# A change to a kernel

A Trainium2 kernel in Tile for eight cores. Each change is traced through the code before it is run; then its result is given, and at the end why.

## The inputs

From the reference program:

~~~python
kernel_name = 'mk_recurrent_d1_jaxref_r4_c8fdad'
~~~

The reference program's inputs, by name, type and shape, before any split over the cores:

~~~text
L0_attn_x: bfloat16 [4, 1024, 256]
L0_attn_w_qkv: bfloat16 [768, 256]
L0_attn_w_out: bfloat16 [256, 256]
L0_ffn_wqkv: bfloat16 [2, 256, 1536]
L0_ffn_q_scale: bfloat16 [2, 64]
L0_ffn_k_scale: bfloat16 [2, 64]
L0_ffn_wo: bfloat16 [2, 512, 256]
L0_ffn_ln_g: bfloat16 [2, 256]
L0_ffn_ln_b: bfloat16 [2, 256]
L0_ffn_w1: bfloat16 [2, 256, 1364]
L0_ffn_b1: bfloat16 [2, 1364]
L0_ffn_w2: bfloat16 [2, 682, 256]
L0_ffn_b2: bfloat16 [2, 256]
~~~

## The kernel

This version passes the check below.

~~~python
import numpy as np
import ml_dtypes
from concourse import mybir
import concourse.bass as bass
from contextlib import ExitStack
BF = mybir.dt.bfloat16
F32 = mybir.dt.float32
H16 = mybir.dt.float16
A = mybir.AluOpType
F = mybir.ActivationFunctionType
HID = 682
NEG = -1e20
CH = [(0, 128), (128, 128), (256, 128), (384, 128), (512, 128), (640, 42)]
def input_shard_spec():
    return {"L0_attn_x": (("core_a", "core_b"), None, None)}
def _pack(c, dt):
    off, o, parts = {}, 0, []
    for k, v in c.items():
        off[k] = (o, v.shape[1])
        parts.append(v)
        o += v.shape[1]
    return np.concatenate(parts, 1).astype(dt), off
def _consts():
    p = np.arange(128)
    col = np.arange(128)
    c = {"ident": np.eye(128)}
    perm = np.zeros((128, 256))
    for sw in range(2):
        for hh in range(2):
            for cc in range(4):
                for s in range(2):
                    for f in range(8):
                        perm[hh * 64 + cc * 16 + s * 8 + f, sw * 128 + hh * 64 + (s ^ sw) * 32 + cc * 8 + f] = 1.0
    c["perm"] = perm
    c["rep"] = (p[:, None] == col[None, :] % 32) * 1.0
    for qk in range(2):
        for hg in range(2):
            c[f"ssq{qk}{hg}"] = (col[None, :] // 8 == 8 * qk + 4 * hg + p[:, None] // 32) * 1.0
            c[f"bc{qk}{hg}"] = (p[:, None] == 8 * (8 * qk + 4 * hg + col[None, :] // 32)) * 1.0
    early = c
    c = {}
    for k in range(4):
        g = np.zeros((128, 135))
        b = np.zeros((128, 128))
        w = np.zeros((128, 128))
        for cc in range(4):
            g[32 * cc + 16, 8 * (4 * k + cc) + 7] = 1.0
            b[8 * (4 * k + cc):8 * (4 * k + cc) + 8, 32 * cc:32 * cc + 16] = 1.0
            hl = (cc % 2) * 4 + 2 * (k % 2) + cc // 2
            for d in range(16):
                w[hl * 16 + d, 32 * cc + d] = 1.0
        c[f"gden{k}"] = g
        c[f"gbc{k}"] = b
        if k < 2:
            c[f"wpad{k}"] = w
    for kd in range(2):
        m = np.full((128, 256), -1.0 / 256)
        m[p, kd * 128 + p] += 1.0
        c[f"cen{kd}"] = m
    c["oct"] = (p[:, None] % 8 == np.arange(256)[None, :] // 32) * 1.0
    c["ones256"] = np.full((128, 128), 1.0 / 256)
    late = c
    t = np.arange(-128, 512)
    f = p % 32
    inv = 1.0 / 10000.0 ** (2.0 * f / 64)
    ang = t[None, :] * inv[:, None]
    base = (2.0 * f + 0.4 * 64) / (1.4 * 64)
    sc = base[:, None] ** ((t[None, :] - 192) / 64.0)
    tl = {"lqc": (8.0 * np.cos(ang) * sc)[:, 128:], "lqs": (8.0 * np.sin(ang) * sc)[:, 128:],
          "lkc": np.cos(ang) / sc, "lks": np.sin(ang) / sc}
    f8 = p % 8
    inv8 = 1.0 / 10000.0 ** (f8 / 8.0)
    sg = np.where((p // 32) % 2 == 1, 1.0, -1.0)
    def tab(t):
        ang = t[None, :] * inv8[:, None]
        return [np.cos(ang), sg[:, None] * np.sin(ang)]
    gtab, sm = [], []
    for h in range(2):
        gtab.append(np.concatenate(tab(np.arange(512)) + tab(np.arange(-512, 0) if h else np.arange(512, 1024)), 1))
        gm = (((p % 32) // 8)[:, None] == np.arange(4)[None, :]) * 1.0
        one = lambda v: np.full((128, 1), v)
        sm.append(np.concatenate([one(float(h)), gm, one(1e-5), one(-30.0), one(15 * np.log(2.0)), one(-15.0),
                                  one(15 * np.log(2.0) + np.log(16.0)), one(0.0), np.zeros((128, 5))], 1))
    bf = ml_dtypes.bfloat16
    j, i = p[:, None], col[None, :]
    prev, own = np.where(i <= j, 0.0, NEG), np.where(i >= j, 0.0, NEG)
    none = np.full((128, 128), NEG)
    safe = {"mask": np.concatenate([prev, own, prev, own], 1), "maskq": np.concatenate([prev.T, own.T], 1)}
    sh = [np.concatenate([prev if h else none, own, prev, own, prev.T if h else none, own.T], 1) for h in range(2)]
    return (_pack(safe, bf), np.concatenate(sh, 0).astype(bf), _pack(early, bf), _pack(late, bf), _pack(tl, np.float16), np.concatenate(gtab, 0).astype(np.float16),
            np.concatenate(sm, 0).astype(np.float32))
def kernel(tc, ins, outs):
    nc = tc.nc
    class Ordered:
        def __init__(self, eng):
            self.eng = eng
        def __getattr__(self, name):
            f = getattr(self.eng, name)
            def call(*a, **k):
                r = f(*a, **k)
                tc.keep_in_program_order(r)
                return r
            return call
    V, S, G, T = Ordered(nc.vector), Ordered(nc.scalar), Ordered(nc.gpsimd), Ordered(nc.tensor)
    (safe_c, soff), safe_h, (early, eoff), (late, loff), (tl, toff), gtab, sm = _consts()
    safe_d = nc.inline_tensor(safe_c, name="csafe")
    safeh_d = nc.inline_tensor(safe_h, name="csafeh")
    early_d = nc.inline_tensor(early, name="cearly")
    late_d = nc.inline_tensor(late, name="clate")
    tl_d = nc.inline_tensor(tl, name="ctab")
    gt_d = nc.inline_tensor(gtab, name="cgtab")
    sm_d = nc.inline_tensor(sm, name="csmall")
    x = ins["L0_attn_x"][0]
    out = outs[0].rearrange("b l d -> (b l) d")
    groups = [list(range(8))]
    pid = nc.partition_id()
    half = pid % 2
    vpid = nc.vector.partition_id()
    slot = (vpid // 2) * 2
    def run(safe, flag):
        es = ExitStack()
        sb = es.enter_context(tc.sbuf_pool(name="sb", bufs=1))
        wk = es.enter_context(tc.sbuf_pool(name="wk", bufs=2)); w0 = es.enter_context(tc.sbuf_pool(name="w0", bufs=1))
        pp = es.enter_context(tc.sbuf_pool(name="pp", bufs=4))
        p4 = es.enter_context(tc.sbuf_pool(name="p4", bufs=4))
        gk = es.enter_context(tc.sbuf_pool(name="gk", bufs=1 if safe else 2))
        pS = es.enter_context(tc.psum_pool(name="pS", bufs=2))
        pA = es.enter_context(tc.psum_pool(name="pA", bufs=1))
        pM = es.enter_context(tc.psum_pool(name="pM", bufs=3))
        def mm(name="mm", shape=(128, 512), dt=F32):
            return pM.tile(list(shape), dt, name=name, tag="mm")
        S.preload_act_table_set("natural_log_exp_and_others")
        es.enter_context(nc.allow_non_contiguous_dma("tiny parameter vectors"))
        ld = nc.sync.dma_start
        xt = sb.tile([128, 8, 256], BF, name="xt")
        ld(out=xt[:, 4:8, :], in_=x[bass.ds(half * 512, 512), :].rearrange("(a p) d -> p a d", p=128))
        ld(out=xt[:, 0:4, :], in_=x[bass.ds(512 - half * 512, 512), :].rearrange("(a p) d -> p a d", p=128))
        sm_t = sb.tile([128, 16], F32, name="smt")
        ld(out=sm_t[:], in_=sm_d[bass.ds(half * 128, 128), :])
        ce = sb.tile([128, early.shape[1]], BF, name="ce")
        ld(out=ce[:], in_=early_d[:, :])
        wqkv, wvl, wo, w1, w2 = [], [], [], [], []
        def load_qkv(l):
            t = p4.tile([128, 2, 1024], BF, name=f"wqkr{l}", tag="k4")
            ld(out=t[:], in_=ins["L0_ffn_wqkv"][l].rearrange("(k p) e -> p k e", p=128)[:, :, 0:1024])
            wqkv.append(t)
            t = sb.tile([128, 2, 512], BF, name=f"wv{l}")
            ld(out=t[:], in_=ins["L0_ffn_wqkv"][l].rearrange("(k p) e -> p k e", p=128)[:, :, 1024:1536])
            wvl.append(t)
        def load_ffn(l):
            t = sb.tile([128, 4, 256], BF, name=f"wo{l}")
            ld(out=t[:], in_=ins["L0_ffn_wo"][l].rearrange("(k p) e -> p k e", p=128))
            wo.append(t)
            t = sb.tile([128, 2, 2 * HID], BF, name=f"w1{l}")
            ld(out=t[:], in_=ins["L0_ffn_w1"][l].rearrange("(k p) e -> p k e", p=128))
            w1.append(t)
            t = sb.tile([128, 6, 256], BF, name=f"w2{l}")
            ld(out=t[:, 0:5, :], in_=ins["L0_ffn_w2"][l][0:640].rearrange("(k p) e -> p k e", p=128))
            ld(out=t[0:42, 5, :], in_=ins["L0_ffn_w2"][l][640:682])
            w2.append(t)
        load_qkv(0)
        qs32 = sb.tile([32, 2, 2, 2], BF, name="qs32")
        ld(out=qs32[:, 0], in_=ins["L0_ffn_q_scale"].rearrange("l (s f) -> f l s", f=32))
        ld(out=qs32[:, 1], in_=ins["L0_ffn_k_scale"].rearrange("l (s f) -> f l s", f=32))
        ct = sb.tile([128, tl.shape[1]], H16, name="ct")
        ld(out=ct[:], in_=tl_d[:, :])
        wg = ins["L0_attn_w_qkv"]
        wst = p4.tile([128, 6, 256], BF, name="wst", tag="k4")
        ld(out=wst[:], in_=wg.rearrange("(a p) d -> p a d", p=128))
        gt_t = sb.tile([128, 2048], H16, name="gtt", tag="gs")
        ld(out=gt_t[:], in_=gt_d[bass.ds(half * 128, 128), :])
        cl_t = sb.tile([128, late.shape[1]], BF, name="clt")
        ld(out=cl_t[:], in_=late_d[:, :])
        load_ffn(0)
        lgb = sb.tile([128, 2, 2, 2], BF, name="lgb")
        ld(out=lgb[:, 0], in_=ins["L0_ffn_ln_g"].rearrange("l (k p) -> p l k", p=128))
        ld(out=lgb[:, 1], in_=ins["L0_ffn_ln_b"].rearrange("l (k p) -> p l k", p=128))
        b1t = sb.tile([128, 4, 6], BF, name="b1t")
        b1v = ins["L0_ffn_b1"].rearrange("l (a h) -> (l a) h", a=2)
        for a in range(4):
            ld(out=b1t[:, a, 0:5], in_=b1v[a, 0:640].rearrange("(k p) -> p k", p=128))
        ld(out=b1t[0:42, :, 5], in_=b1v[:, 640:682].rearrange("a p -> p a"))
        b2t = sb.tile([128, 2, 2], BF, name="b2t")
        ld(out=b2t[:], in_=ins["L0_ffn_b2"].rearrange("l (k p) -> p l k", p=128))
        load_qkv(1)
        load_ffn(1)
        wos = sb.tile([128, 2, 256], BF, name="wos")
        ld(out=wos[:], in_=ins["L0_attn_w_out"].rearrange("(a p) d -> p a d", p=128))
        b2r = sb.tile([1, 256], BF, name="b2r")
        ld(out=b2r[:], in_=ins["L0_ffn_b2"][1:2, :])
        hflag = sm_t[:, 0:1]
        czero = sm_t[:, 10:11]
        eps, cg, cln, cl, clk = (sm_t[:, k:k + 1] for k in (5, 6, 7, 8, 9))
        if safe:
            sc_t = sb.tile([128, safe_c.shape[1]], BF, name="sct")
            ld(out=sc_t[:], in_=safe_d[:, :])
            sh_t = sb.tile([128, 768], BF, name="sht")
            ld(out=sh_t[:], in_=safeh_d[bass.ds(half * 128, 128), :])
        def C(n):
            for tt, of in ((ce, eoff), (cl_t, loff), (ct, toff)) + (((sc_t, soff),) if safe else ()):
                if n in of:
                    o, w = of[n]
                    return tt[:, o:o + w]
        ident = C("ident")
        wqkp = []
        def permute_qk(l, engs):
            t = sb.tile([128, 2, 2, 4, 128], BF, name=f"wqkp{l}", tag="wqkp")
            for qk in range(2):
                for kd in range(2):
                    for s in range(2):
                        engs[qk].tensor_copy(t[:, kd, qk].rearrange("p (hg s) (c f) -> p s hg c f", s=2, f=32)[:, s],
                                             wqkv[l][:, kd, qk * 512:qk * 512 + 512].rearrange("p (hg c s f) -> p s hg c f", c=4, s=2, f=32)[:, s])
            wqkp.append(t)
        def warm(n):
            t = mm("warm")
            for _ in range(n):
                T.matmul(t[:], ident, ce[:, 0:512], start=True, stop=True)
        def ecopy(eng, out_, in_):
            if eng is S:
                S.activation(out_, in_, F.Copy)
            else:
                eng.tensor_copy(out_, in_)
        st = sb.tile([128, 8, 6], F32, name="st")
        mv = sb.tile([128, 8, 2], F32, name="mv")
        rs = sb.tile([128, 8], F32, name="rs")
        xn = p4.tile([128, 8, 256], H16, name="xn", tag="k4")
        xnT = sb.tile([128, 2, 1024], H16, name="xnT", tag="xg")
        identh = sb.tile([128, 128], H16, name="identh")
        vt = sb.tile([128, 5, 8, 66], H16, name="vt")
        gV = sb.tile([128, 8, 16, 32], H16, name="gV")
        G.memset(vt[:, 1:5, :, 64:66], 1.0)
        G.tensor_copy(vt[:, 0, :, 64:66], hflag.unsqueeze(1).to_broadcast([128, 8, 2]))
        XF0 = sb.tile([128, 2, 642], H16, name="XF0", tag="XF")
        def norm_stats(hb):
            for a in range(4 * hb, 4 * hb + 4):
                V.bn_stats(st[:, a, :], xt[:, a, :])
                V.bn_aggr(mv[:, a, :], st[:, a, :])
            sl = slice(4 * hb, 4 * hb + 4)
            S.activation(rs[:, sl], mv[:, sl, 1], F.Ln, bias=eps)
            S.activation(rs[:, sl], rs[:, sl], F.Exp, scale=-0.5)
        def norm_apply(hb):
            for a in range(4 * hb, 4 * hb + 4):
                V.tensor_scalar(out=xn[:, a, :], in0=xt[:, a, :], scalar1=mv[:, a, 0:1], scalar2=rs[:, a:a + 1],
                                op0=A.subtract, op1=A.mult)
        def norm_turn(hb):
            for kd in range(2):
                pt = mm("xtp", (128, 512), H16)
                for a in range(4):
                    T.transpose(pt[:, a * 128:a * 128 + 128], xn[:, 4 * hb + a, kd * 128:kd * 128 + 128], identh[:])
                if hb:
                    V.tensor_copy(XF0[:, kd, 129:641], pt[:])
                else:
                    V.tensor_scalar(out=XF0[:, kd, 0:129], in0=pt[:, 383:512], scalar1=hflag, scalar2=None, op0=A.mult)
                S.activation(xnT[:, kd, 512 * hb:512 * hb + 512], pt[:], F.Copy)
        warm(10)
        V.tensor_copy(identh[:], ident)
        norm_stats(1)
        norm_apply(1)
        permute_qk(0, (G, V))
        norm_turn(1)
        norm_stats(0)
        rp = mm("repp", (128, 8))
        T.matmul(rp[:], C("rep")[0:32], qs32[:].rearrange("p a b c -> p (a b c)"), start=True, stop=True)
        qskf = sb.tile([128, 2, 2, 2], F32, name="qskf")
        V.tensor_copy(qskf[:].rearrange("p a b c -> p (a b c)"), rp[:])
        qskn = sb.tile([128, 2, 2, 2], F32, name="qskn")
        V.tensor_scalar(out=qskn[:], in0=qskf[:], scalar1=-1.0, scalar2=None, op0=A.mult)
        tabs_l = {}
        def prep(l, qk):
            cn, sn, w_ = (("lqc", "lqs", 512), ("lkc", "lks", 640))[qk]
            tb = sb.tile([128, 4, w_], H16, name=f"tab{l}{qk}", tag=f"tab{qk}")
            s1, s2, n2 = qskf[:, qk, l, 0:1], qskf[:, qk, l, 1:2], qskn[:, qk, l, 1:2]
            for k, (src, sc) in enumerate(((cn, s1), (cn, s2), (sn, s1), (sn, n2))):
                V.tensor_scalar(out=tb[:, k, :], in0=C(src), scalar1=sc, scalar2=None, op0=A.mult)
            tabs_l[l, qk] = tb
        lgf = sb.tile([128, 2, 2, 2], F32, name="lgf")
        b2f = sb.tile([128, 2, 2], F32, name="b2f")
        b1f = sb.tile([128, 4, 6], F32, name="b1f")
        def small():
            G.tensor_copy(lgf[:], lgb[:])
            G.tensor_copy(b2f[:], b2t[:])
            G.tensor_copy(b1f[:, :, 0:5], b1t[:, :, 0:5])
            G.tensor_copy(b1f[0:42, :, 5:6], b1t[0:42, :, 5:6])
        def exchange(src, n, name):
            ev = p4.tile([128, 8, n], H16, name=f"ev{name}", tag="k4") if n > 64 else sb.tile([128, 8, n], H16, name=f"ev{name}")
            with tc.collective(replica_groups=groups, shared_outs=[ev[:]], sems=1) as cc:
                (recv,) = cc.sems
                cc.remote_dma_broadcast_einops(ev[:], src, remote_sem=recv, repeat="R p f -> S p R f")
                cc.wait_inc(recv, 16, acquire=[ev[:]])
            return ev
        gQ = sb.tile([128, 2, 4, 512], H16, name="gQ")
        gK = sb.tile([128, 2, 1024], H16, name="gK")
        wqT = sb.tile([128, 2, 2, 2, 2, 128], BF, name="wqT")
        wvT = sb.tile([128, 2, 256], BF, name="wvT")
        def gproj(th, ch, qk):
            tabs = [gt_t[:, (2 * (1 - th) + k) * 512:(2 * (1 - th) + k) * 512 + 512] for k in range(2)]
            eng = G if qk and not ch and not th else V
            ts = []
            for sw in range(2):
                p = mm("gp2")
                for kd in range(2):
                    T.matmul(p[:], wqT[:, kd, qk, ch, sw, :], xnT[:, kd, 512 * th:512 * th + 512], start=(kd == 0), stop=(kd == 1))
                r = gk.tile([128, 512], H16, name=f"gr{sw}")
                ecopy(S, r[:], p[:])
                t = gk.tile([128, 512], H16, name=f"gt{sw}")
                eng.tensor_tensor(out=t[:], in0=r[:], in1=tabs[sw], op=A.mult)
                ts.append(t)
            if qk:
                eng.tensor_tensor(out=gK[:, ch, 512 * th:512 * th + 512], in0=ts[0][:], in1=ts[1][:], op=A.add)
            else:
                t = gk.tile([128, 512], H16, name="gq", tag="gr0")
                V.tensor_tensor(out=t[:], in0=ts[0][:], in1=ts[1][:], op=A.add)
                def masks(cs, eng):
                    for c in cs:
                        eng.tensor_scalar(out=gQ[:, ch, c, :], in0=t[:], scalar1=sm_t[:, 1 + c:2 + c], scalar2=None, op0=A.mult)
                masks((0, 1) if ch == 0 else range(4), G)
                return lambda: masks((2, 3), V)
        def gval(a):
            p = mm("gv")
            for b in range(2):
                for kd in range(2):
                    T.matmul(p[:, b * 256:b * 256 + 256], xnT[:, kd, (a + b) * 128:(a + b) * 128 + 128], wvT[:, kd, :], start=(kd == 0), stop=(kd == 1))
            ecopy(S, gV[:, a:a + 2, :, 0:16], p[:].rearrange("p (b h d) -> p b h d", b=2, d=16))
        def wq_prep(kd):
            for qk in (1, 0):
                pt = mm("wqp")
                for ch in range(2):
                    T.matmul(pt[:, ch * 256:ch * 256 + 256], wst[:, 2 * qk + ch, kd * 128:kd * 128 + 128], C("perm"), start=True, stop=True)
                ecopy(S, wqT[:, kd, qk].rearrange("p a b c -> p (a b c)"), pt[:])
            pt = mm("wvp", (128, 256), BF)
            for a in range(2):
                T.transpose(pt[:, a * 128:a * 128 + 128], wst[:, 4 + a, kd * 128:kd * 128 + 128], ident)
            ecopy(S, wvT[:, kd, :], pt[:])
        late_w = sb.tile([128, 1536], BF, name="late_w")
        woN = late_w[:, 0:512].rearrange("p (a b) -> p a b", a=2)
        woT = late_w[:, 512:1536].rearrange("p (a b) -> p a b", a=4)
        gOn = sb.tile([128, 4, 512], H16, name="gOn")
        dens = sb.tile([128, 128], F32, name="dens")
        def wo_turn():
            pt = mm("woT", (128, 2, 256), BF)
            for ch in range(2):
                for a in range(2):
                    T.transpose(pt[:, ch, a * 128:a * 128 + 128], wos[:, a, ch * 128:ch * 128 + 128], ident)
            V.tensor_copy(woN, pt[:])
        def wo_spread():
            for ch in range(2):
                pt = mm("woP")
                for g in range(2):
                    T.matmul(pt[:, g * 256:g * 256 + 256], C(f"wpad{g}"), woN[:, ch, :], start=True, stop=True)
                V.tensor_copy(woT[:, 2 * ch:2 * ch + 2, :].rearrange("p a b -> p (a b)"), pt[:])
        if safe:
            nident = sb.tile([128, 16], BF, name="nident")
            V.tensor_scalar(out=nident[:], in0=ident[:, 0:16], scalar1=-1.0, scalar2=None, op0=A.mult)
        def transpose_max(mx, n):
            mT = (sb if n == 16 else w0).tile([128, 512], BF, name=f"mT{n}")
            V.memset(mT[:], 0.0)
            p = mm("mTp", (n, 512), BF)
            for b in range(4):
                T.transpose(p[:, b * 128:b * 128 + 128], mx[:, b, :], ident)
            V.tensor_copy(mT[0:n], p[:])
            return mT
        def pick(h):
            return nident[:, h:h + 1].to_broadcast([128, 128])
        def global_max():
            bg(len(pieces))
            mx = w0.tile([128, 4, 16], BF, name="gmx")
            for ch in range(2):
                for hh in range(2):
                    rows = slice(64 * hh, 64 * hh + 64)
                    for c in range(4):
                        for b in range(4):
                            p = pS.tile([128, 2, 512], F32, name="gmp", tag="S")
                            for k in range(2):
                                T.matmul(p[:, k, :], gQ[rows, ch, c, b * 128:b * 128 + 128], gK[rows, ch, 512 * k:512 * k + 512], start=True, stop=True)
                            h = ch * 8 + hh * 4 + c
                            V.tensor_reduce(out=mx[:, b, h:h + 1], in_=p[:].rearrange("p a b -> p (a b)"), op=A.max, axis=mybir.AxisListType.X)
            return transpose_max(mx, 16)
        def gstream():
            units = [(qh, g, m) for qh in range(2) for g in range(4) for m in (4, 5, 6, 7, 0, 1, 2, 3)]
            avs, done, posts = {}, [], []
            def post_a(qh, g, gO):
                dn = mm("gdn", (128, 32))
                for j in range(8):
                    T.matmul(dn[:], C(f"gden{g}")[:, 7 - j:135 - j], gO[:, 32 * j:32 * j + 32], start=(j == 0), stop=(j == 7))
                r = slice(32 * g, 32 * g + 32)
                rd = dens[r, 32 * qh:32 * qh + 32]
                V.reciprocal(rd, dn[r])
                grb = gk.tile([128, 8, 32], BF, name="grb")
                V.tensor_tensor(out=grb[r], in0=C("oct").rearrange("p (j t) -> p j t", j=8)[r], in1=rd.unsqueeze(1).to_broadcast([32, 8, 32]), op=A.mult)
                posts.append(lambda: post_b(qh, g, gO, grb))
            def post_b(qh, g, gO, grb):
                r = slice(32 * g, 32 * g + 32)
                bp = mm("gbp", (128, 256))
                T.matmul(bp[:], C(f"gbc{g}")[r], grb[r].rearrange("p j t -> p (j t)"), start=True, stop=True, tile_position=(32 * g, 0))
                V.tensor_tensor(out=gOn[:, g, 256 * qh:256 * qh + 256], in0=gO[:], in1=bp[:], op=A.mult)
            def finish(k):
                for _ in range(k):
                    (qh, g, m), P = done.pop(0)
                    if m == 4:
                        avs[qh, g] = pA.tile([128, 256], F32, name="gav", tag="gav")
                    av = avs[qh, g]
                    for pos in range(4):
                        cc, hh = pos // 2, pos % 2
                        head = (g // 2) * 8 + hh * 4 + 2 * (g % 2) + cc
                        T.matmul(av[32 * pos:32 * pos + 32, :], gV[:, m, head, :], P[:, hh, cc, :], start=(m == 4), stop=(m == 3), tile_position=(0, 32 * pos))
                    if m == 3:
                        gO = gk.tile([128, 256], BF, name="gO")
                        V.tensor_copy(gO[:], av[:])
                        posts.append(lambda qh=qh, g=g, gO=gO: post_a(qh, g, gO))
            gmT = global_max() if safe else None
            for n, (qh, g, m) in enumerate(units):
                ch = g // 2
                sps = pS.tile([128, 2, 2, 256], F32, name="gSp", tag="S")
                for cc in range(2):
                    for hh in range(2):
                        rows = slice(64 * hh, 64 * hh + 64)
                        T.matmul(sps[:, hh, cc, :], gK[rows, ch, m * 128:m * 128 + 128], gQ[rows, ch, 2 * (g % 2) + cc, 256 * qh:256 * qh + 256], start=True, stop=not safe)
                        if safe:
                            T.matmul(sps[:, hh, cc, :], pick(ch * 8 + hh * 4 + 2 * (g % 2) + cc), gmT[:, 256 * qh:256 * qh + 256], start=False, stop=True)
                P = pp.tile([128, 2, 2, 256], BF, name="gP", tag="gP")
                S.activation(P[:], sps[:], F.Exp, scale=0.25, bias=czero if safe else cg)
                done.append(((qh, g, m), P))
                if n % 2:
                    if posts:
                        posts.pop(0)()
                    if n > 1:
                        finish(2)
                yield len(units) - 1 - n
            finish(2)
            yield -1
            while posts:
                posts.pop(0)()
        stream = gstream()
        def fill(n):
            for _ in range(n):
                next(stream, None)
        def layer(l, XF, halo, plan):
            def wcol(qk, hg, s):
                return lambda kd: wqkp[l][:, kd, qk, 2 * hg + s, :]
            e1 = S if l == 0 else V
            qr = w0.tile([128, 4, 512], H16, name="qr", tag="tA")
            kr = w0.tile([128, 4, 640], H16, name="kr", tag="tB")
            q2 = w0.tile([128, 4, 512], BF, name="q2", tag="tC")
            k2 = w0.tile([128, 4, 640], BF, name="k2", tag="tE")
            def proj(qk):
                for ci in range(4):
                    p = mm("qp")
                    w = wcol(qk, ci // 2, ci % 2)
                    T.matmul(p[:], w(0), XF[:, 0, 129:641], start=True, stop=False)
                    T.matmul(p[:, 1:512], w(1), XF[:, 1, 129:640], start=False, stop=True)
                    if qk:
                        ecopy(V if ci == 2 else S, kr[:, ci, 128:640], p[:])
                        (G if ci < 1 else V).tensor_tensor(out=k2[:, ci, 128:640], in0=kr[:, ci, 128:640], in1=kr[:, ci, 128:640], op=A.mult)
                    else:
                        ecopy(V if ci == 2 else S, qr[:, ci, :], p[:])
                        V.tensor_tensor(out=q2[:, ci, :], in0=qr[:, ci, :], in1=qr[:, ci, :], op=A.mult)
            def vproj(b, eng):
                p = mm("vp")
                for kd in range(2):
                    T.matmul(p[:], XF[:, kd, 1 - kd + 128 * b:129 - kd + 128 * b], wvl[l][:, kd, :], start=(kd == 0), stop=(kd == 1))
                ecopy(eng, vt[:, b, :, 0:64], p[:].rearrange("p (h d) -> p h d", d=64))
            proj(1)
            bg(plan.get("bg0", 0))
            if l == 0:
                prep(0, 1)
            fill(plan.get("proj", 0))
            halo(XF)
            ph = mm("khp")
            pc = mm("c0p", (128, 8))
            for ci in range(4):
                w = wcol(1, ci // 2, ci % 2)
                for kd in range(2):
                    T.matmul(ph[:, ci * 128:ci * 128 + 128], w(kd), XF[:, kd, 1 - kd:129 - kd], start=(kd == 0), stop=(kd == 1))
            for n in range(8):
                w = wcol(n // 4, n % 4 // 2, n % 2)
                for kd in range(2):
                    T.matmul(pc[:, n:n + 1], w(kd), XF[:, kd, 129 - kd:130 - kd], start=(kd == 0), stop=(kd == 1))
            ecopy(S, kr[:, :, 0:128], ph[:].rearrange("p (c t) -> p c t", c=4))
            cz = w0.tile([128, 8], F32, name="c0")
            V.tensor_copy(cz[:], pc[:])
            V.tensor_copy(kr[:, :, 128], cz[:, 4:8])
            V.tensor_tensor(out=k2[:, :, 0:129], in0=kr[:, :, 0:129], in1=kr[:, :, 0:129], op=A.mult)
            proj(0)
            V.tensor_copy(qr[:, :, 0], cz[:, 0:4])
            V.tensor_tensor(out=q2[:, :, 0], in0=qr[:, :, 0], in1=qr[:, :, 0], op=A.mult)
            if l == 0:
                prep(0, 0)
            sq = w0.tile([128, 640], F32, name="sq", tag="f3")
            rq = w0.tile([128, 640], BF, name="rq")
            fill(plan.get("proj0", 0))
            sp = mm("ssqp")
            for n, (qk, ci) in enumerate([(1, c) for c in range(4)] + [(0, c) for c in range(4)]):
                T.matmul(sp[:], C(f"ssq{qk}{ci // 2}"), k2[:, ci, 128:640] if qk else q2[:, ci, :], start=(n == 0), stop=(n == 7))
            V.tensor_scalar(out=sq[:, 128:640], in0=sp[:], scalar1=1e-24, scalar2=None, op0=A.max)
            sp2 = mm("ssqh", (128, 128))
            for ci in range(4):
                T.matmul(sp2[:], C(f"ssq1{ci // 2}"), k2[:, ci, 0:128], start=(ci == 0), stop=(ci == 3))
            V.tensor_scalar(out=sq[:, 0:128], in0=sp2[:], scalar1=1e-24, scalar2=None, op0=A.max)
            fill(plan.get("proj1", 0))
            if l:
                for b in (2, 3, 4):
                    vproj(b, V)
            S.activation(sq[:], sq[:], F.Ln, scale=2.0 ** 30)
            S.activation(rq[:], sq[:], F.Exp, scale=-0.5, bias=cln)
            if l == 0:
                rest = gproj(1, 0, 0)
            Q = w0.tile([128, 4, 512], H16, name="Q", tag="tQ")
            K = w0.tile([128, 4, 640], H16, name="K", tag="tK")
            def spread(hg):
                bs = wk.tile([128, 1152], BF, name="bs")
                for n, (c0, c1, d0, c) in enumerate(((128, 640, 128, f"bc1{hg}"), (0, 128, 0, f"bc1{hg}"), (128, 640, 640, f"bc0{hg}"))):
                    bk = mm("rkb", (128, c1 - c0))
                    T.matmul(bk[:], C(c), rq[:, c0:c1], start=True, stop=True)
                    ecopy(S, bs[:, d0:d0 + c1 - c0], bk[:])
                return bs
            def rope(hg, bs):
                kn = w0.tile([128, 2, 640], H16, name="kn")
                qn = w0.tile([128, 2, 512], H16, name="qn")
                two = lambda ap, w: ap.unsqueeze(1).to_broadcast([128, 2, w])
                V.tensor_tensor(out=kn[:], in0=kr[:, 2 * hg:2 * hg + 2, :], in1=two(bs[:, 0:640], 640), op=A.mult)
                t1 = w0.tile([128, 2, 640], H16, name="t3")
                t2 = w0.tile([128, 2, 640], H16, name="t4")
                V.tensor_tensor(out=t1[:], in0=kn[:], in1=tabs_l[l, 1][:, 0:2, :], op=A.mult)
                V.tensor_tensor(out=t2[:], in0=kn[:], in1=tabs_l[l, 1][:, 2:4, :], op=A.mult)
                for s in range(2):
                    (V if hg else G).tensor_tensor(out=K[:, 2 * hg + s, :], in0=t1[:, s, :], in1=t2[:, 1 - s, :], op=A.add)
                V.tensor_tensor(out=qn[:], in0=qr[:, 2 * hg:2 * hg + 2, :], in1=two(bs[:, 640:1152], 512), op=A.mult)
                t1 = w0.tile([128, 2, 512], H16, name="t5")
                t2 = w0.tile([128, 2, 512], H16, name="t6")
                V.tensor_tensor(out=t1[:], in0=qn[:], in1=tabs_l[l, 0][:, 0:2, :], op=A.mult)
                V.tensor_tensor(out=t2[:], in0=qn[:], in1=tabs_l[l, 0][:, 2:4, :], op=A.mult)
                for s in range(2):
                    V.tensor_tensor(out=Q[:, 2 * hg + s, :], in0=t1[:, s, :], in1=t2[:, 1 - s, :], op=A.add)
            On = w0.tile([128, 4, 512], H16, name="On", tag="tC")
            rdl = dens[:, 64 + 32 * l:96 + 32 * l].rearrange("p (s n) -> p s n", n=4)
            ots = {}
            def local_max(hg):
                mx = w0.tile([128, 4, 4], BF, name="lmx")
                for c in range(4):
                    rows = slice(32 * c, 32 * c + 32)
                    for b in range(4):
                        p = mm("lmp", (128, 256))
                        T.matmul(p[:], ident, sh_t[:, 512:768] if b == 0 else C("maskq"), start=True, stop=False)
                        for s in range(2):
                            T.matmul(p[:], Q[rows, 2 * hg + s, b * 128:b * 128 + 128], K[rows, 2 * hg + s, b * 128:b * 128 + 256], start=False, stop=(s == 1))
                        V.tensor_reduce(out=mx[:, b, c:c + 1], in_=p[:], op=A.max, axis=mybir.AxisListType.X)
                return transpose_max(mx, 4)
            lm = {}
            def scores(hg, qh):
                sps = [pS.tile([128, 2, 4, 128], F32, name="Sp", tag="S") for _ in range(2)]
                if safe:
                    lm[hg] = local_max(hg)
                    for c in range(4):
                        T.matmul(sps[c // 2][:, c % 2].rearrange("p a b -> p (a b)"), ident, sh_t[:, 0:512] if qh == 0 else C("mask"), start=True, stop=False)
                for kb, o, n, c0 in ((2 * qh, 0, 1, 0), (2 * qh + 1, 1, 2, 0), (2 * qh + 2, 3, 1, 1)):
                    for s in range(2):
                        for c in range(4):
                            rows = slice(32 * c, 32 * c + 32)
                            q0 = 256 * qh + 128 * c0
                            T.matmul(sps[c // 2][:, c % 2, o:o + n, :], K[rows, 2 * hg + s, kb * 128:kb * 128 + 128],
                                     Q[rows, 2 * hg + s, q0:q0 + 128 * n], start=(s == 0 and not safe), stop=(s == 1 and not safe))
                if safe:
                    for c in range(4):
                        pk = pick(c)
                        for o, b in ((0, 0), (1, 0), (2, 1), (3, 1)):
                            T.matmul(sps[c // 2][:, c % 2, o, :], pk, lm[hg][:, (2 * qh + b) * 128:(2 * qh + b) * 128 + 128], start=False, stop=(o == 3))
                Ps = []
                for sp in sps:
                    P = pp.tile([128, 2, 4, 128], BF, name="P", tag="P")
                    S.activation(P[:], sp[:], F.Exp, bias=czero if safe else cl)
                    Pv = P[:].rearrange("p e (a o) i -> p e a o i", o=2)
                    for o, sg in ((0, -1), (1, 1)):
                        G.affine_select(out=Pv[:, :, :, o, :], in_=Pv[:, :, :, o, :], pattern=[[0, 2], [0, 2], [sg, 128]], base=0,
                                        channel_multiplier=-sg, compare_op=A.is_ge, fill=0.0)
                    Ps.append(P)
                return Ps
            def values(pr, qh, P):
                ot = mm("ot", (128, 2, 2, 65))
                for e in range(2):
                    h = 2 * pr + e
                    for qb in range(2):
                        for i in range(2):
                            T.matmul(ot[:, qb, e, :], P[:, e, 2 * qb + i, :], vt[:, 2 * qh + qb + i, h, 0:65], start=(i == 0), stop=(i == 1))
                rd = rdl[:, 2 * pr + qh, :].rearrange("p (a b) -> p a b", a=2)
                V.reciprocal(rd, ot[:, :, :, 64])
                on = wk.tile([128, 2, 2, 64], H16, name="on")
                V.tensor_tensor(out=on[:], in0=ot[:, :, :, 0:64], in1=rd.unsqueeze(3).to_broadcast([128, 2, 2, 64]), op=A.mult)
                return on
            def turn(hg, qh, ons):
                for k, on in enumerate(ons):
                    oT = mm("oT", (128, 256), H16)
                    for qb in range(2):
                        T.transpose(oT[:, qb * 128:qb * 128 + 128], on[:, qb].rearrange("p a b -> p (a b)"), identh[:])
                    V.tensor_copy(On[:, 2 * hg + k, 256 * qh:256 * qh + 256], oT[:])
            XA = w0.tile([128, 2, 514], H16, name="XA")
            hcn = w0.tile([128, 2, 2, 512], H16, name="hcn", tag="tE")
            hc, hn = hcn[:, 0], hcn[:, 1]
            def out_half(qh):
                c0 = 256 * qh
                p = mm("wop", (128, 2, 256))
                for o in range(2):
                    for pr in range(4):
                        T.matmul(p[:, o, :], wo[l][:, pr, o * 128:o * 128 + 128], On[:, pr, c0:c0 + 256], start=(pr == 0), stop=(pr == 3))
                V.tensor_tensor(out=XA[:, :, 1 + c0:257 + c0], in0=p[:], in1=XF[:, :, 129 + c0:385 + c0], op=A.add)
            def ln_a(qh):
                c0, c1 = ((0, 257), (257, 512))[qh]
                n = c1 - c0
                hv = hc[:, :, c0:c1]
                for o in range(2):
                    p = mm("cp", (128, n))
                    for kd in range(2):
                        T.matmul(p[:], C(f"cen{kd}")[:, o * 128:o * 128 + 128], XA[:, kd, 1 - kd + c0:1 - kd + c1], start=(kd == 0), stop=(kd == 1))
                    ecopy((V, S)[o], hv[:, o, :], p[:])
                h2 = wk.tile([128, 2, n], BF, name="h2", tag="t1")
                V.tensor_tensor(out=h2[:], in0=hv, in1=hv, op=A.mult)
                return c0, c1, n, hv, h2
            def ln_b(c0, c1, n, hv, h2):
                p = mm("varp", (128, n))
                for o in range(2):
                    T.matmul(p[:], C("ones256"), h2[:, o, :], start=(o == 0), stop=(o == 1))
                lv = wk.tile([128, n], F32, name="lv", tag="t2")
                rst = wk.tile([128, n], H16, name="rst", tag="rst")
                S.activation(lv[:], p[:], F.Ln, bias=eps)
                S.activation(rst[:], lv[:], F.Exp, scale=-0.5)
                nv = hn[:, :, c0:c1]
                V.tensor_tensor(out=nv, in0=hv, in1=rst[:].unsqueeze(1).to_broadcast([128, 2, n]), op=A.mult)
                for o in range(2):
                    V.tensor_scalar(out=nv[:, o, :], in0=nv[:, o, :], scalar1=lgf[:, 0, l, o:o + 1], scalar2=lgf[:, 1, l, o:o + 1],
                                    op0=A.mult, op1=A.add)
            bss = [spread(0)]
            rope(0, bss[0])
            if l == 0:
                rest()
            bss.append(spread(1))
            fill(plan.get("norm", 0))
            bg(plan.get("bg1", 0))
            for b in ((1, 0) if l else (4, 3)):
                vproj(b, S)
            fill(plan.get("rope", 0))
            steps = [(0, 1), (1, 1), (0, 0), (1, 0)]
            Ps = {0: scores(*steps[0])}
            rope(1, bss[1])
            if l == 0:
                fill(2)
                for b in (2, 1, 0):
                    vproj(b, S)
                bg(2)
                fill(2)
                bg(1)
            fill(plan.get("att0", 0))
            ons = {}
            for i in range(1, 5):
                if i < 4:
                    Ps[i] = scores(*steps[i])
                if i >= 2:
                    turn(*steps[i - 2], ons.pop(i - 2))
                hg, qh = steps[i - 1]
                ons[i - 1] = [values(2 * hg + k, qh, P) for k, P in enumerate(Ps.pop(i - 1))]
                if l == 0 and i in (1, 2):
                    prep(1, 2 - i)
                if l == 1 and i < 3:
                    (wo_turn, wo_spread)[i - 1]()
                if i == 3:
                    out_half(1)
                    ev = exchange(XA[:, 1, 505:513], 8, f"a{l}")
                    if l == 0:
                        bg(1)
                        small()
                if i < 4:
                    fill(plan.get("att", 0))
                if i == 1:
                    bg(plan.get("bg3", 0))
            fill(plan.get("att4", 0))
            la = ln_a(1)
            turn(*steps[3], ons.pop(3))
            fill(plan.get("ln0", 0))
            if l == 0:
                permute_qk(1, (G, G))
            out_half(0)
            ln_b(*la)
            fill(plan.get("ln1", 0))
            V.tensor_scalar(out=XA[:, 1, 0:1], in0=ev[:, bass.ds(slot, 1), 7], scalar1=hflag, scalar2=None, op0=A.mult)
            la = ln_a(0)
            fill(plan.get("ln", 0))
            ln_b(*la)
            S.preload_act_table_set("gelu_and_others")
            warm(6)
            ht = w0.tile([128, 6, 512], BF, name="ht", tag="tB")
            gl = w0.tile([128, 6, 512], BF, name="gl", tag="tK")
            def gate(c2):
                pg = pS.tile([128, 2, 512], F32, name="pg", tag="S")
                for ci in (2 * c2, 2 * c2 + 1):
                    c0, cw = CH[ci]
                    for kd in range(2):
                        T.matmul(pg[0:cw, ci % 2, :], w1[l][:, kd, HID + c0:HID + c0 + cw], hn[:, kd, :], start=(kd == 0), stop=(kd == 1))
                for ci in (2 * c2, 2 * c2 + 1):
                    cw = CH[ci][1]
                    S.activation(gl[0:cw, ci, :], pg[0:cw, ci % 2, :], F.Gelu, bias=b1f[0:cw, 2 * l + 1, ci:ci + 1])
            def up(ci):
                c0, cw = CH[ci]
                pa = mm("ap")
                for kd in range(2):
                    T.matmul(pa[0:cw], w1[l][:, kd, c0:c0 + cw], hn[:, kd, :], start=(kd == 0), stop=(kd == 1))
                V.scalar_tensor_tensor(out=ht[0:cw, ci, :], in0=pa[0:cw], scalar=b1f[0:cw, 2 * l, ci:ci + 1], in1=gl[0:cw, ci, :],
                                       op0=A.add, op1=A.mult)
            gate(0)
            gate(1)
            up(0)
            gate(2)
            up(1)
            S.preload_act_table_set("natural_log_exp_and_others")
            if l == 0:
                bg(len(pieces))
            for ci in range(2, 6):
                up(ci)
                if ci < 4:
                    fill(plan.get("ffn", 0))
            fill(2 * plan.get("ffn", 0))
            if l == 1:
                return XA, ht
            XN = sb.tile([128, 2, 642], H16, name="XF1", tag="XF")
            for o in range(2):
                p = mm("w2p")
                for ci, (c0, cw) in enumerate(CH):
                    T.matmul(p[:], w2[l][0:cw, ci, o * 128:o * 128 + 128], ht[0:cw, ci, :], start=(ci == 0), stop=(ci == 5))
                V.scalar_tensor_tensor(out=XN[:, o, 129:641], in0=p[:], scalar=b2f[:, l, o:o + 1], in1=XA[:, o, 1:513], op0=A.add, op1=A.add)
            fill(plan.get("w2", 0))
            xs = sb.tile([128, 2, 129], H16, name="xs")
            V.tensor_copy(xs[:], XN[:, :, 512:641])
            ev = exchange(xs[:].rearrange("p a b -> p (a b)"), 258, "x")
            def halo_x(XN):
                V.tensor_scalar(out=XN[:, :, 0:129], in0=ev[:, bass.ds(slot, 1), :].rearrange("p o (a b) -> p (o a) b", a=2), scalar1=hflag, scalar2=None, op0=A.mult)
            return XN, halo_x
        pieces = [lambda: wq_prep(0), lambda: wq_prep(1), lambda: gproj(1, 0, 1), lambda: (gval(4), gval(6)),
                  lambda: gproj(0, 0, 1), lambda: (gval(0), gval(2)), lambda: gproj(1, 1, 1), lambda: gproj(1, 1, 0), lambda: gproj(0, 1, 1)]
        def bg(n):
            for piece in [pieces.pop(0) for _ in range(min(n, len(pieces)))]:
                piece()
        def halo_0(XF):
            norm_apply(0)
            norm_turn(0)
            G.memset(gV[:], 1.0)
        X1, halo_x = layer(0, XF0, halo_0, {"bg0": 2, "bg1": 1, "att": 2, "bg3": 1, "att4": 2, "ln0": 2, "ln1": 1, "ln": 2, "ffn": 1, "w2": 3})
        XA, ht = layer(1, X1, halo_x, {"proj": 2, "proj0": 2, "proj1": 1, "norm": 1, "rope": 1, "att0": 3, "att": 2, "att4": 2, "ln0": 1, "ln1": 1, "ln": 2, "ffn": 1})
        ones1 = sb.tile([1, 128], BF, name="ones1")
        G.memset(ones1[:], 1.0)
        if not safe:
            okt = sb.tile([128, 128], F32, name="okt")
            okc = sb.tile([128, 1], F32, name="okc")
            okb = sb.tile([128, 8], BF, name="okb")
            okh = sb.tile([128, 8], H16, name="okh")
            evf = sb.tile([128, 8, 8], H16, name="evf")
        fin = sb.tile([128, 4, 256], BF, name="fin", tag="XF")
        fS = sb.tile([128, 4, 256], F32, name="fS", tag="gs")
        ex = p4.tile([128, 4, 256], F32, name="ex", tag="k4")
        evs = [p4.tile([128, 8, 256], BF, name=f"every{t}", tag="k4") for t in range(3)]
        evs.append(sb.tile([128, 8, 256], BF, name="every3", tag="xg"))
        ov = out.rearrange("(r t p) d -> t p r d", r=8, t=4)
        def silu(t):
            h, e, u = fS[:, t:t + 2, :], ex[:, 0:2, :], ex[:, 2:4, :]
            V.tensor_scalar(out=u, in0=h, scalar1=0.0, scalar2=None, op0=A.min)
            V.tensor_scalar(out=h, in0=h, scalar1=0.0, scalar2=None, op0=A.max)
            V.tensor_tensor(out=e, in0=u, in1=h, op=A.subtract)
            yield
            S.activation(e, e, F.Exp)
            V.tensor_tensor(out=u, in0=u, in1=e, op=A.mult)
            V.tensor_tensor(out=h, in0=h, in1=u, op=A.add)
            yield
            S.activation(u, e, F.Ln, bias=1.0)
            S.activation(e, u, F.Exp, scale=-1.0)
            V.tensor_tensor(out=h, in0=h, in1=e, op=A.mult)
            yield
        gates = (k for t in (0, 2) for k in silu(t))
        for t in range(4):
            p = mm("fp", (128, 256))
            for ci, (c0, cw) in enumerate(CH):
                T.matmul(p[:], ht[0:cw, ci, t * 128:t * 128 + 128], w2[1][0:cw, ci, :], start=(ci == 0), stop=False)
            T.matmul(p[:], ones1[:], b2r[:], start=False, stop=False)
            for o in range(2):
                T.matmul(p[:, o * 128:o * 128 + 128], XA[:, o, 1 + t * 128:129 + t * 128], identh[:], start=False, stop=(o == 1))
            V.tensor_copy(fS[:, t, :], p[:])
            if t:
                next(gates)
            fill(2)
        sps = {}
        def out_part(t, gs):
            for g in gs:
                if g == 0:
                    sps[t] = mm("sp", (128, 256))
                T.matmul(sps[t][:], gOn[:, g, t * 128:t * 128 + 128], woT[:, g, :], start=(g == 0), stop=(g == 3))
        def gate_part(t):
            pr_ = wk.tile([128, 256], F32, name="pr_", tag="t2")
            V.tensor_tensor(out=pr_[:], in0=sps[t][:], in1=fS[:, t, :], op=A.mult)
            V.tensor_tensor(out=fin[:, t, :], in0=pr_[:], in1=xt[:, 4 + t, :], op=A.add)
        def final(qh, more):
            check = not safe and not more
            shared = [evs[t][:] for t in (2 * qh, 2 * qh + 1)] + ([evf[:]] if check else [])
            with tc.collective(replica_groups=groups, shared_outs=shared, sems=len(shared)) as cc:
                for k in range(2):
                    t = 2 * qh + k
                    out_part(t, range(4) if more else (3,))
                    gate_part(t)
                    cc.remote_dma_broadcast_einops(evs[t][:], fin[:, t, :], remote_sem=cc.sems[k], repeat="R p f -> S p R f")
                if check:
                    V.tensor_scalar(out=okt[:], in0=dens[:], scalar1=1e-30, scalar2=None, op0=A.is_ge)
                    V.scalar_tensor_tensor(out=okt[:], in0=dens[:], scalar=1e20, in1=okt[:], op0=A.is_le, op1=A.mult)
                    V.tensor_reduce(out=okc[:], in_=okt[:], op=A.min, axis=mybir.AxisListType.X)
                    V.tensor_copy(okb[:], okc[:].to_broadcast([128, 8]))
                    p = mm("okp", (128, 8))
                    T.matmul(p[:], C("ones256"), okb[:], start=True, stop=True)
                    V.tensor_copy(okh[:], p[:])
                    cc.remote_dma_broadcast_einops(evf[:], okh[:], remote_sem=cc.sems[2], repeat="R p f -> S p R f")
                if more:
                    while True:
                        left = next(stream)
                        next(gates, None)
                        if left == 0:
                            for t in (2, 3):
                                out_part(t, range(3))
                        if left < 0:
                            break
                    for _ in stream:
                        pass
                if check:
                    cc.wait_inc(cc.sems[2], 16, acquire=[evf[:]])
                for k in range(2):
                    cc.wait_inc(cc.sems[k], 16, acquire=[evs[2 * qh + k][:]])
            if check:
                sums = sb.tile([1, 1], F32, name="sums")
                V.tensor_reduce(out=sums[:], in_=evf[0:1, :, 0], op=A.add, axis=mybir.AxisListType.X)
                V.tensor_scalar(out=flag[:], in0=sums[:], scalar1=256.0, scalar2=None, op0=A.mult)
            for t in (2 * qh, 2 * qh + 1):
                nc.sync.dma_start(out=ov[t], in_=evs[t][:])
        final(0, True)
        final(1, False)
        es.close()
    with tc.sbuf_pool(name="keep", bufs=1) as keep:
        flag = keep.tile([1, 1], mybir.dt.int32, name="flag")
        run(False, flag)
        good = nc.values_load(flag[:], min_val=0, max_val=1024)
        with tc.If(good < 1024):
            run(True, None)
~~~

## The check

Each version is built for the chip and then run in the instruction-level simulator with its race detector on. The run must end, and the outputs must be finite and agree with the reference within bounds. A version can fail by a data race, a semaphore race, a deadlock, NaN or inf, wrong values, a read of memory that it has not written, or a refusal by the build. The simulator fills memory that was never written with NaN and refuses most reads of bytes that still belong to an earlier tile. Tile gives a tile its slot at its first write; tiles of one tag take their slots in the order in which the code first writes them, while other ready work may be reordered; a deadlock over slots is found when the kernel is built.

## Change 1, to the kernel above

~~~diff
--- before.py
+++ after.py
@@ -308,13 +308,14 @@
             if qk:
                 eng.tensor_tensor(out=gK[:, ch, 512 * th:512 * th + 512], in0=ts[0][:], in1=ts[1][:], op=A.add)
             else:
-                t = gk.tile([128, 512], H16, name="gq", tag="gr0")
+                t = w0.tile([128, 512], H16, name="gq", tag="f3")
                 V.tensor_tensor(out=t[:], in0=ts[0][:], in1=ts[1][:], op=A.add)
                 def masks(cs, eng):
                     for c in cs:
                         eng.tensor_scalar(out=gQ[:, ch, c, :], in0=t[:], scalar1=sm_t[:, 1 + c:2 + c], scalar2=None, op0=A.mult)
-                masks((0, 1) if ch == 0 else range(4), G)
-                return lambda: masks((2, 3), V)
+                if ch:
+                    masks(range(4), G)
+                return lambda cs: masks(cs, V)
         def gval(a):
             p = mm("gv")
             for b in range(2):
@@ -630,7 +631,7 @@
             bss = [spread(0)]
             rope(0, bss[0])
             if l == 0:
-                rest()
+                rest((0, 1))
             bss.append(spread(1))
             fill(plan.get("norm", 0))
             bg(plan.get("bg1", 0))
@@ -639,14 +640,13 @@
             fill(plan.get("rope", 0))
             steps = [(0, 1), (1, 1), (0, 0), (1, 0)]
             Ps = {0: scores(*steps[0])}
+            if l == 0:
+                fill(2)
+                vproj(2, S)
             rope(1, bss[1])
             if l == 0:
-                fill(2)
-                for b in (2, 1, 0):
-                    vproj(b, S)
+                rest((2, 3))
                 bg(2)
-                fill(2)
-                bg(1)
             fill(plan.get("att0", 0))
             ons = {}
             for i in range(1, 5):
@@ -668,8 +668,9 @@
                         small()
                 if i < 4:
                     fill(plan.get("att", 0))
-                if i == 1:
-                    bg(plan.get("bg3", 0))
+                if l == 0 and i < 3:
+                    bg(1)
+                    vproj(2 - i, S)
             fill(plan.get("att4", 0))
             la = ln_a(1)
             turn(*steps[3], ons.pop(3))
@@ -740,7 +741,7 @@
             norm_apply(0)
             norm_turn(0)
             G.memset(gV[:], 1.0)
-        X1, halo_x = layer(0, XF0, halo_0, {"bg0": 2, "bg1": 1, "att": 2, "bg3": 1, "att4": 2, "ln0": 2, "ln1": 1, "ln": 2, "ffn": 1, "w2": 3})
+        X1, halo_x = layer(0, XF0, halo_0, {"bg0": 2, "bg1": 1, "att0": 1, "att": 2, "bg3": 1, "att4": 2, "ln0": 2, "ln1": 1, "ln": 2, "ffn": 1, "w2": 3})
         XA, ht = layer(1, X1, halo_x, {"proj": 2, "proj0": 2, "proj1": 1, "norm": 1, "rope": 1, "att0": 3, "att": 2, "att4": 2, "ln0": 1, "ln1": 1, "ln": 2, "ffn": 1})
         ones1 = sb.tile([1, 128], BF, name="ones1")
         G.memset(ones1[:], 1.0)
~~~

### Trace

1. Hunks in order.
 - `gproj`, query case: `gq` moves from pool `gk` tag `gr0` to `w0` (bufs=1) tag `f3`, which `sq` [128, 640] F32 uses. For ch=0 no mask is issued inside `gproj`; the returned lambda takes `cs` and runs `masks(cs, V)`. For ch=1 all four masks stay on G.
 - `layer`: `rest()` becomes `rest((0, 1))` after `rope(0, ...)`.
 - After the first `scores`: at l=0, `fill(2)` and `vproj(2, S)` move ahead of `rope(1, ...)`. After it come `rest((2, 3))` and `bg(2)`. The second `fill(2)`, a `bg(1)` and `vproj` 1 and 0 leave this place.
 - Loop: at l=0, i=1 and 2, `bg(1)` and `vproj(2 - i, S)` replace `bg3`.
 - Plan: `"att0": 1` is added, and `bg3` is no longer read.

2. Is the new `gq` legal in its slot? It needs 512 x 2 = 1024 bytes and `sq` has 640 x 4 = 2560, so `f3` does not grow. The operation is a VectorE multiply-add family operation in SBUF, fp16, as before. The closure's `t` is the last binding, the `gq` tile, because the `sw` loop ended earlier. The lambda's one argument is supplied at both call sites, and `bg` ignores what `piece()` returns.

3. Does `sq` block the first `gq`? The last read of `sq` is `S.activation(sq[:], sq[:], F.Ln...)` followed by `S.activation(rq[:], sq[:], F.Exp...)`, both written before `rest = gproj(1, 0, 0)`. V's write of `gq` waits for S to finish those, and S waits for nothing later. That is a forward wait only.

4. Values side at l=0. `steps` is (0,1), (1,1), (0,0), (1,0). `values` reads `vt[:, 2 * qh + qb + i]`. At i=1 and i=2, qh=1, so blocks 2, 3, 4: blocks 4 and 3 come from the loop before `scores`, and block 2 from the moved `vproj(2, S)`. At i=3 and i=4, qh=0, so blocks 0, 1, 2: block 1 is written at the end of i=1 and block 0 at the end of i=2. All precede their reads.

5. Stream in `run(False, flag)`. `pieces` are numbered 0 to 8. `bg0` consumes 0 and 1, `bg1` consumes 2 (`gproj(1, 0, 1)`).
 - `fill(2)` emits n=0, 1: g=0, m=4, 5. They read `gQ[.., 0, c=0,1]`, written by `rest((0, 1))`, and `gK` ch 0 columns 512..768, written by piece 2. No `finish` yet, since `n > 1` is false.
 - `rest((2, 3))`, then pieces 3 (`gV` 4..7) and 4 (`gK` ch 0 first half). `att0` emits n=2 (m=6).
 - i=1: n=3 finishes units 0, 1 with `gV` 4, 5; n=4 (m=0) uses piece 4. Then piece 5 (`gV` 0..3).
 - i=2: n=5, 6, then piece 6. i=3: `bg(1)` runs piece 7 before the fills; n=7 finishes m=0, 1 from piece 5; n=8 (g=1) reads c=2, 3, written by `rest((2, 3))`.
 - `att4`, `ln0`, `ln1`, `ln` emit n=9 to 15. n=16 (ch 1) follows `bg(len(pieces))`, which ran piece 8.
 On this path every unit reads written tiles.

6. `f3` on the fast path. First `gq`: last readers are the V masks of `rest((2, 3))`. Second `gq`, in piece 7, is written at i=3, later on V. Then `sq` of layer 1 waits for G's four masks of piece 7. All waits point backwards in program order.

7. The code is also traced for `run(True, None)`, inside `with tc.If(good < 1024)`. It is built whatever the value of `good`. What differs in the stream? On the first `next(stream)`, `gmT = global_max() if safe else None` executes, and its first line is `bg(len(pieces))`. So the first `fill` empties the whole list at that point.

8. Where is that first `fill` now? For l=0 the `proj`, `proj0`, `proj1`, `norm` and `rope` entries are absent, so nothing fires before `scores(*steps[0])`. Then `fill(2)` runs, ahead of `rope(1, bss[1])` and `rest((2, 3))`. With pieces 0, 1, 2 consumed, pieces 3 to 8 run there, and piece 7 is `gproj(1, 1, 0)`: a query projection that creates the second `gq` in `f3`.

9. Who holds `f3` at that moment? The first `gq`, from `gproj(1, 0, 0)`. Its readers are `rest((0, 1))`, already issued, and `rest((2, 3))`, issued later. A release depends on all accessors of the tile, so the single `f3` slot is free only after the two masks of `rest((2, 3))`.

10. Can those masks run early? They are `V.tensor_scalar`, and V is `Ordered`, which calls `tc.keep_in_program_order(r)` on each instruction. The second `gq`'s first write, `V.tensor_tensor(out=t[:], ...)`, also is on V and precedes them in the code. So V's write waits for the slot; the slot waits for V's later masks; those masks wait behind the write. `w0` has `bufs=1`, so no second slot breaks the cycle. It depends on no data and no timing.

11. Was this cycle present before? There `rest()` issued its masks before any `fill`, so the older `gq` had no later reader when `global_max` drained the list. The moved `fill(2)` and the split `rest` create it.

12. A second fault sits at the same place: `global_max` loops `for c in range(4)` over `gQ[rows, ch, c, ...]`, and ch=0, c=2, 3 are written only by `rest((2, 3))`. In the safe branch that would be a read of bytes that its `gQ` has not written yet, but only if that branch is executed, which the printed lines suggest happens only when the density check fails.

13. Weighing: the fast path closes throughout. The safe branch holds a slot cycle on `f3`, certain on every schedule given V's pinned order and met while the kernel is built, before any simulated read. The unwritten `gQ` read ranks after it, since it needs execution. The forecast is a deadlock over slots reported at build.

Verdict before the run: it deadlocks (chance of passing: 5 in 100).

### Result

The version deadlocked.

~~~text
concourse.bass_interp.DeadlockException: Deadlock detected!
Tile gq_3262 (needed by I-3263, InstTensorTensor from kernel.py::100) is waiting for a slot of tag 'f3' of pool 'w0' (bufs=1); all of that tag's slots are held by gq_2983.
Tile gmp_3292 (needed by I-3293, InstMatmult from kernel.py::100) is waiting for a slot of tag 'S' of pool 'pS' (bufs=2); all of that tag's slots are held by gmp_3284, gmp_3288.
If the tiles on a line above must be live at the same time, raise bufs= for their tag or give some of them another tag.
Core 0, ins I-3264, InstTensorScalarPtr from kernel.py::100 deadlocked waiting for instruction I-3263, InstTensorTensor from kernel.py::100 to complete in instruction I-3264
Core 0, ins I-3265, InstTensorScalarPtr from kernel.py::100 deadlocked waiting for instruction I-3263, InstTensorTensor from kernel.py::100 to complete in instruction I-3265
Core 0, ins I-3282, InstTensorTensor from /opt
~~~

## Trying a fix

Steps 8 to 10 found it: gq_3262 is piece 7's tile, gq_2983 the first projection's, still owed `rest((2, 3))`. The gmp_3292 line is downstream of blocked V. Moving `rest((2, 3))` before the draining `fill(2)` also cures step 12's unwritten `gQ` read.

~~~diff
--- before.py
+++ after.py
@@ -642,9 +642,9 @@
             Ps = {0: scores(*steps[0])}
             if l == 0:
+                rest((2, 3))
                 fill(2)
                 vproj(2, S)
             rope(1, bss[1])
             if l == 0:
-                rest((2, 3))
                 bg(2)
             fill(plan.get("att0", 0))
~~~

The last readers of the first `gq` now precede, on V, both the drain inside `global_max` and the second `gq`. All four ch 0 slices of `gQ` are written before `global_max` reads them. No tile, tag or size changes, and the fast path keeps its unit and piece order. The remaining risk is a second cycle that the build had not reached, from draining ahead of `rope(1, bss[1])`; none shows in the `gk`, `pS` or `mm` tiles. Chance of passing: 90 in 100.

The patched version passed the check.

The run confirms that, with `rest((2, 3))` ahead of `fill(2)`, the slot cycle is gone and no second one shows; the patched version was not run on a chip. The patch cures the fault. It gives up part of the change: in `run(False, flag)`, which had no cycle, masks 2 and 3 again precede `rope(1, bss[1])` on V. The pass does not show that the safe arm's `gQ` reads were simulated.

## Why change 1 failed

The deciding rule, from the Tile rules and the message, is that a slot is released only after all accessors of its tile. With `bufs=1` and a pinned V order, a reader on V that is written after the next tile's first write, also on V, can never run to free that slot.

Before the change `gq` lay in tag `gr0` of `gk`, and `rest()` issued the last masks of the first projection ahead of the first step of the stream. The change put `fill(2)` before the last two masks.

On a chip. The build stops while the instructions are being ordered, so no program exists and nothing reaches a chip.

The trace in hindsight. Steps 8 to 10 decided it, and the message confirms them.

Step 2 is false in "VectorE multiply-add family operation": the write is a `tensor_tensor` with `op=A.add`. Step 12's "density check" is misnamed: `dens` holds reciprocals of the softmax denominators, and the check bounds those.

Step 12's second fault is real in the code as an order, but was not run by itself. The patched version does not have it, since all four masks of the first projection are issued before the first `fill`.

Step 5's count of the fast path holds. The patched version keeps that order of units and pieces, and its pass supports the count.

To carry over. When a tile's reader comes to stand after a call or a generator's step, trace what that call issues in every build of the body, the fallback branch included. If it first writes a tile that needs the reader's slot, on the same ordered engine as the reader, the two wait for each other.
